# A change to a kernel

A Trainium2 kernel in raw Bass. Each change is traced through the code before it is run; then its result is given, and at the end why.

## The inputs

From the reference program:

~~~python
kernel_name = 'mk_rec_standalone_d1_rec_r8_c4a14f'
~~~

The reference program's inputs, by name, type and shape:

~~~text
r_edge_index: int32 [2, 125000]
r_cate_features: int32 [5, 125000]
L0_rec_cont_features: float32 [8, 125000]
L0_rec_node_emb: float32 [62500, 64]
L0_rec_cate_table: float32 [1250, 64]
L0_rec_Wc: float32 [320, 64]
L0_rec_bc: float32 [64]
L0_rec_ln1_g: float32 [64]
L0_rec_ln1_b: float32 [64]
L0_rec_bn_g: float32 [8]
L0_rec_bn_b: float32 [8]
L0_rec_Wq: float32 [8, 64]
L0_rec_bq: float32 [64]
L0_rec_ln2_g: float32 [64]
L0_rec_ln2_b: float32 [64]
L0_rec_Wm: float32 [128, 64]
L0_rec_bm: float32 [64]
L0_rec_ln3_g: float32 [64]
L0_rec_ln3_b: float32 [64]
L0_rec_Wf: float32 [192, 1]
L0_rec_bf: float32 [1]
~~~

## The kernel

This version passes the check below. Parts that the changes do not touch are left out, as marked.

~~~python
import concourse.bass as bass
from concourse import mybir
from contextlib import ExitStack
import numpy as np
N = 62500
D = 64
E = 125000
OFF = 1250
CATE = 5
CONT = 8
LAYERS = 3
EPS = 1e-5
P = 125
COLS = E // P
HI = N // P
HALF = COLS // 2
TOP = 8
ROUND = 2 * TOP
ROUNDS_MAX = -(-HALF // TOP)
RS = 12
LISTW = (ROUNDS_MAX + 1) * ROUND
FILL_SRC = -float(2 ** 25)
FILL_DST = -float(2 ** 25) + 65534.0
SB = 1000
TILES = SB // P
NSB = E // SB
BLK = 500
NB = SB // BLK
KT = OFF // P
NKT = CATE * KT
RING = 10
GR = 4
TB = BLK // P
PRIME = 1
GSTEP = 10
XROWS = 6 * CONT
XPARTS = ((0, 0), (0, 1), (0, 2), (1, 0), (1, 1), (2, 0))
F_MAX = 13
def rec_kernel(nc, src_e, dst_e, cate, cont, node_emb, tableT, Wc, bc, ln1_g, ln1_b, bn_g, bn_b,
               Wq6, partmask, bq, ln2_g, ln2_b, Wm, bm, ln3_g, ln3_b, Wf, bf, y):
    f32, bf16, f16, i32 = mybir.dt.float32, mybir.dt.bfloat16, mybir.dt.float16, mybir.dt.int32
    ALU, ACT, AX = mybir.AluOpType, mybir.ActivationFunctionType, mybir.AxisListType
    RMAX = bass.bass_isa.ReduceOp.max
    ds = bass.ds
    ctx = ExitStack()
    with ctx:
        def sb(name, shape, dt=f32):
            return ctx.enter_context(nc.sbuf_tensor(name, shape, dt))
        def sem(name):
            return ctx.enter_context(nc.semaphore(name))
        cate16_d = nc.dram_tensor("cate16_d", [NSB, CATE * SB], f16, kind="Internal").ap()
        cxp_d = [nc.dram_tensor(f"cxp{k}_d", [NSB, CONT * SB], bf16, kind="Internal").ap() for k in range(3)]
        u_d = [nc.dram_tensor(f"u{l}_d", [N, 4], f32, kind="Internal").ap() for l in range(LAYERS)]
        out_d = nc.dram_tensor("out_d", [N, 2], f32, kind="Internal").ap()
        yd_d = nc.dram_tensor("yd_d", [E, 1], f32, kind="Internal").ap()
        def views(area):
            at = [0]
            def take(shape, dt=f32):
                words = int(np.prod(shape[1:])) * (2 if dt in (f16, bf16) else 4) // 4
                v = area[0:shape[0], at[0]:at[0] + words]
                at[0] += words
                assert at[0] <= area.shape[1], (at[0], area.shape)
                if dt != f32:
                    v = v.bitcast(dt)
                if len(shape) > 2:
                    names = "abcd"[:len(shape) - 1]
                    v = v.rearrange(f"p ({' '.join(names)}) -> p {' '.join(names)}", **dict(zip(names, shape[1:])))
                return v
            return take
        wide = sb("wide", [128, 15500])
        take = views(wide)
        cont_f = take([P, CONT, SB])
        cate_i = take([P, CATE * SB], i32)
        cate_h = take([P, CATE * SB], f16)
        take = views(wide)
        take([P, CONT * SB])
        cont_part = take([P, CONT, SB], bf16)
        take = views(wide)
        tabT = take([D, OFF])
        Tf = take([P, KT, CATE, D])
        take = views(wide)
        onehot = [take([P, SB], f16) for _ in range(RING)]
        cate_b = [take([P, CATE, SB], f16) for _ in range(2)]
        lo_part = [take([D, BLK]) for _ in range(NB)]
        SD = [take([128, BLK]) for _ in range(NB)]
        R = [take([128, BLK]) for _ in range(NB)]
        cx = [take([XROWS, SB], bf16) for _ in range(2)]
        listmem = sb("listmem", [P, 5 * LISTW])
        take = views(listmem)
        col_key = take([P, 2, HALF])
        valid = take([P, COLS], i32)
        dst_f = take([P, COLS])
        packed = views(listmem)([P, 5, LISTW], i32)
        CH = 20
        NCH = HI // CH
        nodemem = sb("nodemem", [P, 2 * CH * D])
        take = views(nodemem)
        nchunk = [take([P, CH, D]) for _ in range(2)]
# ... lines 99 to 142 left out
        bstat = sb("bstat", [P, 4, CONT])
        sqj = sb("sqj", [P, SB])
        bnp = sb("bnp", [P, 2, CONT])
        onesm = sb("onesm", [P, P])
        pidx_i = sb("pidx_i", [P, 1], i32)
        pidx = sb("pidx", [P, 1])
        wc = sb("wc", [D, CATE, D])
        wsum = sb("wsum", [128, 8])
        T16 = sb("T16", [P, KT, CATE, 2 * D], f16)
        bcb = sb("bcb", [P, D])
        tmax = sb("tmax", [128, 2])
        sc_i = sb("sc_i", [128, 2], i32)
# ... lines 155 to 159 left out
        bqr = sb("bqr", [1, D])
        one1 = sb("one1", [1, 1])
        bqc = sb("bqc", [128, 1])
# ... lines 163 to 173 left out
        X = [[sb(f"X{q}{b}", [128, BLK]) for b in range(NB)] for q in range(2)]
        SQ = [sb(f"SQ{b}", [128, BLK]) for b in range(NB)]
        ZB = [sb(f"ZB{b}", [P, TB, D + 1]) for b in range(NB)]
        ZQ = [sb(f"ZQ{b}", [P, TB, D]) for b in range(NB)]
        var3 = sb("var3", [P, COLS])
        num3 = sb("num3", [P, COLS])
        bank = [ctx.enter_context(nc.psum_tensor(f"bank{k}", [128, 512], f32)) for k in range(8)]
        psA = [[bank[2 * q + b] for b in range(NB)] for q in range(2)]
        acc = [bank[4], bank[5]]
        psCV, psZ = bank[6], bank[7]
        psT, psX, psO, psS = [bank[0], bank[1]], [bank[2], bank[3]], [bank[4], bank[5]], bank[6]
        s_ends, s_cate, s_cont, s_par, s_tabT = sem("ends_loaded"), sem("cate_loaded"), sem("cont_loaded"), sem("params_loaded"), sem("tabT_loaded")
        s_w4 = sem("w4_loaded")
        s_nch = [sem(f"nodes_loaded{k}") for k in range(2)]
        s_iota, s_dve, s_id = sem("iotas_ready"), sem("dve_chain"), sem("ident_ready")
        s_xt, s_xs, s_xo = sem("nodes_transposed"), sem("nodesT_copied"), sem("nodes_projected")
        s_cmax, s_call, s_nr = sem("counts_ready"), sem("counts_reduced"), sem("rounds_ready")
        s_cateh, s_cxp, s_store = sem("cate16_ready"), sem("features_part_ready"), sem("scratch_stored")
        s_bs, s_bt, s_bsq, s_sqs, s_bv = sem("bn_sums"), sem("bn_totals"), sem("bn_centred"), sem("bn_squares"), sem("bn_sqrt")
        s_wc, s_tps, s_tev = sem("wc_ready"), sem("T_product"), sem("T_copied")
        s_tmax, s_tall, s_bqp, s_bqd = sem("tmax_ready"), sem("tmax_reduced"), sem("bq_ready"), sem("bq_column")
# ... lines 195 to 210 left out
        s_sslot, s_sg, s_sout = sem("src_slots_ready"), [sem("s_gathered0"), sem("s_gathered1")], sem("ys_copied")
        s_own = {e: sem(f"carries_waits_{e}") for e in ("dve", "pool", "sp", "pe")}
        t_cate = [sem(f"t_cate_loaded{q}") for q in range(2)]
        t_cx = [sem(f"t_cx_loaded{q}") for q in range(2)]
# ... lines 215 to 224 left out
        BACK = TOP + PRIME
        block = ctx.enter_context(nc.Block())
        def rows(v, n, parts):
            return v.rearrange("(o c) -> o c", o=1).broadcast_to([parts, n])
        NPAR = 17
        PASS_SB = RS + 2
        TAIL = 1 + len(passes) * PASS_SB
        def schedule(eng, body, between):
            body(0, 0, 0, prev=False)
            for n in range(len(passes)):
                i0 = 1 + n * PASS_SB
                with eng.Fori(0, RS // 2) as it:
                    body(2 * it + i0, 1, it + i0 // 2, graph=(n, 2 * it))
                    body(2 * it + (i0 + 1), 0, it + (i0 + 1) // 2, graph=(n, 2 * it + 1))
                between(n)
                body(i0 + RS, 1, (i0 + RS) // 2, nodes=n)
                body(i0 + RS + 1, 0, (i0 + RS + 1) // 2)
            with eng.Fori(0, (NSB - TAIL - 2) // 2) as it:
                body(2 * it + TAIL, 1, it + TAIL // 2)
                body(2 * it + (TAIL + 1), 0, it + (TAIL + 1) // 2)
            body(NSB - 2, 1, (NSB - 2) // 2)
            body(NSB - 1, 0, (NSB - 1) // 2, last=True)
        @block.sync
        def _(sp):
            sp.dma_start(cate_i, cate).then_inc(s_cate, 16)
            sp.dma_start(cont_f, cont.rearrange("s (c k) -> s c k", c=CONT)).then_inc(s_cont, 16)
            def par(dst, src):
                sp.dma_start(dst, src).then_inc(s_par, 16)
            par(wc[:, :, :], Wc.rearrange("d (c k) -> d c k", c=CATE))
            par(bcb[:, :], rows(bc, D, P))
            par(bnp[:, 0, :], rows(bn_g, CONT, P))
            par(bnp[:, 1, :], rows(bn_b, CONT, P))
            par(wq6[:, :], Wq6)
            par(pmask[:, :], partmask)
            par(bqr[:, :], rows(bq, D, 1))
            for k, (g, b) in enumerate(((ln1_g, ln1_b), (ln2_g, ln2_b))):
                par(g12[D * k:D * k + D, :], g.rearrange("(c o) -> c o", o=1))
                par(b12[D * k:D * k + D, :], b.rearrange("(c o) -> c o", o=1))
            par(wm[:, 0:D], Wm)
            for k, v in enumerate((ln3_g, ln3_b, Wf[2 * D:3 * D], bm)):
                par(v3[:, k, :], rows(v, D, 128))
            par(bfb[:, :], rows(bf, 1, P))
            sp.wait_ge(s_cateh, 1)
            sp.dma_start(cate16_d, cate_h).then_inc(s_store, 16)
            for k in range(3):
                sp.wait_ge(s_cxp, k + 1)
                sp.dma_start(cxp_d[k].rearrange("s (c k) -> s c k", c=CONT), cont_part).then_inc(s_store, 16)
            sp.wait_ge(s_store, 64)
            sp.dma_start(tabT, tableT).then_inc(s_tabT, 16)
            def load(i, q):
                sp.dma_start(cate_b[q],
                             cate16_d[ds(i, 1), :].broadcast_to([P, CATE * SB]).rearrange("p (c k) -> p c k", c=CATE)).then_inc(t_cate[q], 16)
                for g, (a, _) in enumerate(XPARTS):
                    sp.dma_start(cx[q][g * CONT:(g + 1) * CONT, :],
                                 cxp_d[a][ds(i, 1), :].rearrange("o (c k) -> (o c) k", c=CONT)).then_inc(t_cx[q], 16)
            sp.wait_ge(s_prep, 1)
            load(0, 0)
            load(1, 1)
            def body(i, q, u, prev=True, graph=None, nodes=None, last=False):
                if not prev or last:
                    return
                sp.wait_ge(t_oh, i * NKT)
                sp.sem_inc(s_own["sp"], 1)
                sp.wait_ge(t_C, i * NB)
                sp.sem_inc(s_own["sp"], 1)
                load(i + 1, 1 - q)
            schedule(sp, body, lambda n: None)
            sp.wait_ge(s_y, 1)
            sp.dma_start(y, ys[:, :]).then_inc(s_out, 16)
            sp.wait_ge(s_out, 16)
        @block.gpsimd
        def _(pool):
            G = nc.gpsimd
# ... lines 298 to 301 left out
            pool.wait_ge(s_id, 1)
            G.affine_select(out=ident[:, :], in_=ident[:, :], compare_op=ALU.not_equal, fill=1.0, base=0,
                            pattern=[[-1, P]], channel_multiplier=1).then_inc(s_id, 1)
            pool.wait_ge(s_cmax, 1)
            G.partition_all_reduce(call[:, :], cmax[:, :], P, RMAX).then_inc(s_call, 1)
            pool.wait_ge(s_tmax, 1)
            G.partition_all_reduce(tmax[:, 1:2], tmax[:, 0:1], 128, RMAX).then_inc(s_tall, 1)
            pool.wait_ge(s_nr, 1)
            rounds = pool.value_load(nround[0:1, 1:2], min_val=RS, max_val=ROUNDS_MAX)
            def gather(out, table, index, done):
                G.indirect_dma_start(out=out, out_offset=None, in_=table,
                                     in_offset=bass.IndirectOffsetOnAxis(index, 0)).then_inc(done, 16)
            for l in range(LAYERS):
                k = passes[l + 1]
                pool.wait_ge(s_umax, l + 1)
                G.partition_all_reduce(umax[:, 1:2], umax[:, 0:1], P, RMAX).then_inc(s_uall, 1)
                pool.wait_ge(s_utab, l + 1)
                pool.dma_start(u_d[l].rearrange("(p h) k -> p h k", p=P), utab).then_inc(s_ust, 16)
# ... lines 320 to 331 left out
            pool.wait_ge(s_outst, 16)
            pool.dma_start(dlast[:, :], out_d[N - 1:N, 1:2].broadcast_to([P, 1])).then_inc(s_dl, 16)
            G.memset(yd[:, :], 0.0).then_inc(s_ydf, 1)
            pool.wait_ge(s_dl, 16)
# ... lines 336 to 372 left out
            def src_out(c, q):
                pool.wait_ge(s_sg[q], (c - q) * (8 * GSTEP))
                pool.sem_inc(s_own["pool"], 1)
                G.tensor_copy(ys[:, ds((c - 2) * GSTEP, GSTEP)], gs[q][:, :, 0]).then_inc(s_sout, 1)
                pool.wait_ge(s_sout, c - 1)
                pool.sem_inc(s_own["pool"], 1)
            NSTEP = COLS // GSTEP
# ... lines 380 to 386 left out
        @block.tensor
        def _(pe):
            mm = nc.tensor.matmul
            for k in range(2):
                pe.wait_ge(s_bs, k + 1)
                mm(psS[0:P, 8 * k:8 * k + CONT], lhsT=onesm[:, :], rhs=bstat[:, k, :], start=True, stop=True).then_inc(s_bt, 1)
            pe.wait_ge(s_id, 2)
            pe.wait_ge(s_w4, 65)
            groups = [(c, g) for c in range(NCH) for g in range(0, CH // 2, 4)]
            def project(m):
                c, g = groups[m]
                npair = min(4, CH // 2 - g)
                pe.wait_ge(s_xs, m + 1)
                for t in range(npair):
                    hi2 = c * CH + 2 * (g + t)
                    o = psO[hi2 * 2 // 500]
                    last = mm(o[0:P, hi2 * 2 % 500:hi2 * 2 % 500 + 4], lhsT=xT[m % 2][:, t * P:(t + 1) * P], rhs=w4[:, :],
                              start=True, stop=True, skip_group_check=True)
                last.then_inc(s_xo, 1)
            for m, (c, g) in enumerate(groups):
                if g == 0:
                    pe.wait_ge(s_nch[c % 2], 16 * (c // 2 + 1))
                if m >= 2:
                    pe.wait_ge(s_xs, m - 1)
                for t in range(min(4, CH // 2 - g)):
                    last = nc.tensor.transpose(psX[m % 2][0:128, t * P:(t + 1) * P],
                                               nchunk[c % 2][:, 2 * (g + t):2 * (g + t) + 2, :].rearrange("p h d -> p (h d)"), ident[:, :])
                last.then_inc(s_xt, 1)
                if m:
                    project(m - 1)
            project(len(groups) - 1)
            pe.wait_ge(s_bqp, 1)
            mm(psS[D:2 * D, 16:17], lhsT=bqr[:, :], rhs=one1[:, :], start=True, stop=True).then_inc(s_bqd, 1)
            pe.wait_ge(s_wc, 1)
            pe.wait_ge(s_tabT, 16)
            for j in range(KT):
                if j >= 2:
                    pe.wait_ge(s_tev, j - 1)
                mm(psT[j % 2][0:P, 0:CATE * D], lhsT=tabT[:, j * P:(j + 1) * P], rhs=wc[:, :, :].rearrange("d c k -> d (c k)"),
                   start=True, stop=True).then_inc(s_tps, 1)
            pe.wait_ge(s_ready, 1)
            pe.wait_ge(s_nr, 1)
            rounds = pe.value_load(nround[0:1, 0:1], min_val=1, max_val=ROUNDS_MAX)
            pe.wait_ge(s_prep, 1)
            def zero_product(c, start):
                return mm(acc[c][0:P, 0:HI], lhsT=zero_l[:, :], rhs=iota16[:, :], start=start, stop=not start,
                          skip_group_check=True)
            def pass_start(n):
                if n:
                    pe.wait_ge(s_accz, n)
                for c in range(2):
                    zero_product(c, True)
# ... lines 439 to 450 left out
            def feature_product(i, q, u, b, prev):
# ... lines 452 to 458 left out
                mm(psCV[D:2 * D, 0:BLK], lhsT=wqx[:, :], rhs=cx[q][:, b * BLK:(b + 1) * BLK],
                   start=True, stop=True).then_inc(t_C, 1)
            def variances(i, b):
                pe.wait_ge(t_sq, i * NB + (b + 1))
                if b == 0:
                    pe.wait_ge(t_Cfree, i * NB + (NB + PRIME))
                else:
                    pe.wait_ge(t_ln, i * NB + (b + PRIME))
                mm(psCV[:, 0:BLK], lhsT=blockones[:, :], rhs=SQ[b][:, :], start=True, stop=True).then_inc(t_V, 1)
            def last_product(i, b):
                pe.wait_ge(t_R, i * NB + (b + 1 + PRIME))
# ... lines 470 to 473 left out
                last.then_inc(t_Z, 1)
            def body(i, q, u, prev=True, graph=None, nodes=None, last=False):
                if not prev:
                    pass_start(0)
                for kt in range(NKT):
                    c, j = kt // KT, kt % KT
                    pe.wait_ge(t_oh, i * NKT + (kt + 1))
                    for b in range(NB):
                        if kt == 0:
                            pe.wait_ge(t_Afree, i * NB + (b + 1))
                        ins = mm(psA[q][b][:, 0:BLK], lhsT=T16[:, j, c, :], rhs=onehot[kt % RING][:, b * BLK:(b + 1) * BLK],
                                 start=kt == 0, stop=kt == NKT - 1)
                        if kt == NKT - 1 and b == 0:
                            ins.then_inc(t_A, 1)
                    ins.then_inc(t_ohfree, 1)
                    if graph and kt % 3 == 2:
                        graph_tile(graph[0], graph[1], kt // 3)
                    if prev and kt in (6, 12):
                        variances(i - 1, int(kt == 12))
                    if kt in (18, 31):
                        feature_product(i, q, u, int(kt == 31), prev)
                    if prev and kt in (25, 34):
                        last_product(i - 1, int(kt == 34))
            def between(n):
                with pe.If(rounds > RS):
                    with pe.Fori(RS, rounds) as r:
                        for t in range(ROUND):
                            graph_tile(n, r, t)
                for c in range(2):
                    ins = zero_product(c, False)
                ins.then_inc(s_pass, 1)
                if n + 1 < len(passes):
                    pass_start(n + 1)
# ... lines 507 to 512 left out
        def _(act):
            A = nc.scalar.activation
            act.dma_start(ends[:, 0, :], src_e).then_inc(s_ends, 16)
            act.dma_start(ends[:, 1, :], dst_e).then_inc(s_ends, 16)
            act.wait_ge(s_w4, 1)
            for k in range(2):
                for c in range(2):
                    act.dma_start(w4[D * k:D * k + D, 2 * k + c:2 * k + c + 1],
                                  Wf[c * D:(c + 1) * D].rearrange("(d o) -> d o", o=1)).then_inc(s_w4, 16)
            for c in range(2):
                act.dma_start(nchunk[c], node_emb[:, c * CH * D:(c + 1) * CH * D].rearrange("p (c d) -> p c d", d=D)).then_inc(s_nch[c], 16)
            for c in range(CONT):
                act.wait_ge(s_bsq, c + 1)
                if c:
                    act.wait_ge(s_sqs, c)
                A(sqj[:, :], cont_f[:, c, :], ACT.Square, accum_out=bstat[:, 1, c:c + 1]).then_inc(s_sqs, 1)
            act.wait_ge(s_bv, 1)
            A(bstat[:, 3, :], bstat[:, 2, :], ACT.Sqrt).then_inc(s_bv, 1)
            per = -(-(CH // 2) // 4)
            for m in range(NCH * per):
                c, g = m // per, m % per
                w = min(4, CH // 2 - 4 * g) * P
                act.wait_ge(s_xt, m + 1)
                if m >= 2:
                    act.wait_ge(s_xo, m - 1)
                A(xT[m % 2][:, 0:w], psX[m % 2][:, 0:w], ACT.Copy).then_inc(s_xs, 1)
                if g == per - 1 and c + 2 < NCH:
                    act.dma_start(nchunk[c % 2], node_emb[:, (c + 2) * CH * D:(c + 3) * CH * D].rearrange("p (c d) -> p c d", d=D)).then_inc(s_nch[c % 2], 16)
            act.wait_ge(s_nr, 1)
            rounds = act.value_load(nround[0:1, 0:1], min_val=1, max_val=ROUNDS_MAX)
            act.wait_ge(s_prep, 1)
            def feature_evac(i, q, b, prev=True):
                act.wait_ge(t_C, i * NB + (b + 1))
                if prev:
                    act.wait_ge(t_xn, (i - 1) * NB + PRIME)
                A(X[q][b][D:2 * D, :], psCV[D:2 * D, 0:BLK], ACT.Identity, bias=bqc[D:2 * D, :]).then_inc(t_Cfree, 1)
            def lo_copy(i, q, b):
                if b == 0:
                    act.wait_ge(t_A, i + 1)
                else:
                    act.wait_ge(t_ohfree, i * NKT + (NKT + RING))
                act.wait_ge(t_x, i * NB + PRIME)
                A(lo_part[b], psA[q][b][D:2 * D, 0:BLK], ACT.Copy, scale=sc_i[0:D, 0:1].bitcast(f32)).then_inc(t_lo, 1)
            def square(i, q, b):
                act.wait_ge(t_x, i * NB + (b + 1 + PRIME))
                act.wait_ge(t_Cfree, i * NB + (b + 1 + PRIME))
                act.wait_ge(t_V, i * NB + PRIME)
                A(SQ[b][:, :], X[q][b][:, :], ACT.Square).then_inc(t_sq, 1)
            def rstd(i, b):
                act.wait_ge(t_V, i * NB + (b + 1 + PRIME))
                act.wait_ge(t_R, i * NB + PRIME)
                A(SD[b], psCV[:, 0:BLK], ACT.Ln, bias=eps[:, :]).then_inc(t_ln, 1)
                act.wait_ge(t_ln, i * NB + (b + 1 + PRIME))
                A(SD[b], SD[b], ACT.Exp, scale=-0.5).then_inc(t_sd, 1)
            def relu(i, b):
                act.wait_ge(t_xn, i * NB + (b + 1 + PRIME))
                act.wait_ge(t_Z, i * NB + PRIME)
                A(R[b], SD[b], ACT.Relu, scale=g12[:, :], bias=b12[:, :]).then_inc(t_R, 1)
            def last_square(i, b):
                act.wait_ge(t_zb, i * NB + (b + 1 + PRIME))
                act.wait_ge(t_red, i * NB + PRIME)
                A(ZQ[b][:, :, :], ZB[b][:, :, 0:D], ACT.Square).then_inc(t_zq, 1)
            def graph_tile(n, r, t):
                k = passes[n]
# ... lines 577 to 583 left out
                ins.then_inc(s_lo[k], 1)
            def body(i, q, u, prev=True, graph=None, nodes=None, last=False):
                if not prev:
                    feature_evac(i, q, 0, False)
                    feature_evac(i, q, 1, False)
                    return
                order = {0: lambda: lo_copy(i - 1, 1 - q, 0), 1: lambda: lo_copy(i - 1, 1 - q, 1),
                         2: lambda: square(i - 1, 1 - q, 0), 4: lambda: square(i - 1, 1 - q, 1),
                         8: lambda: rstd(i - 1, 0), 14: lambda: rstd(i - 1, 1),
                         19: lambda: feature_evac(i, q, 0), 21: lambda: relu(i - 1, 0), 28: lambda: relu(i - 1, 1),
                         32: lambda: feature_evac(i, q, 1), 40: lambda: last_square(i - 1, 0), 46: lambda: last_square(i - 1, 1)}
                for kt in range(NKT):
                    if kt in order:
                        order[kt]()
                    if graph and graph[0] and kt % 3 == 2 and kt < 3 * ROUND:
                        graph_tile(graph[0], graph[1], kt // 3)
                    if nodes == 0 and kt == 8:
                        act.wait_ge(s_degm, 1)
                        A(degm[:, :], degm[:, :], ACT.Sqrt).then_inc(s_degs, 1)
            def between(n):
                if n:
                    with act.If(rounds > RS):
                        with act.Fori(RS, rounds) as r:
                            for t in range(ROUND):
                                graph_tile(n, r, t)
# ... lines 609 to 619 left out
        def _(dve):
            V = nc.vector
            chain = [0]
            def link(ins):
                chain[0] += 1
                ins.then_inc(s_dve, 1)
                dve.wait_ge(s_dve, chain[0])
            V.memset(w4[:, :], 0.0).then_inc(s_w4, 1)
            V.memset(onesm[:, :], 1.0)
            for x in primed:
                dve.sem_inc(x, PRIME)
            dve.sem_inc(t_ohfree, RING)
            dve.sem_inc(t_Afree, 2 * NB)
            for k in passes:
                dve.sem_inc(s_ohu[k], GR)
                dve.sem_inc(s_hi[k], PRIME)
            for k in passes[1:]:
                dve.sem_inc(s_lo[k], BACK)
            dve.wait_ge(s_cate, 16)
            V.tensor_copy(cate_h, cate_i).then_inc(s_cateh, 1)
            dve.wait_ge(s_cont, 16)
            V.tensor_reduce(bstat[:, 0, :], cont_f, AX.X, ALU.add).then_inc(s_bs, 1)
            dve.wait_ge(s_bt, 1)
            link(V.tensor_scalar(bstat[:, 0, :], psS[0:P, 0:CONT], 1.0 / E, None, ALU.mult))
            for c in range(CONT):
                V.tensor_scalar(cont_f[:, c, :], cont_f[:, c, :], bstat[:, 0, c:c + 1], None, ALU.subtract).then_inc(s_bsq, 1)
            dve.wait_ge(s_iota, 3)
            V.tensor_copy(pidx[:, :], pidx_i[:, :])
# ... lines 648 to 655 left out
            link(V.tensor_reduce(cnt[:, :], valid.rearrange("p (h c) -> p h c", h=2), AX.X, ALU.add))
            V.tensor_reduce(cmax[:, :], cnt[:, :], AX.X, ALU.max).then_inc(s_cmax, 1)
            flat = "p h c -> p (h c)"
            V.memset(keys[:, 0, :, :], FILL_SRC)
# ... lines 660 to 665 left out
            dve.wait_ge(s_call, 1)
            link(V.tensor_scalar(nround[:, 2:3], call[:, :], float(TOP - 1), float(TOP), ALU.add, ALU.max))
            link(V.tensor_scalar(nround[:, 0:1], nround[:, 2:3], 3, None, ALU.arith_shift_right))
            V.tensor_scalar(nround[:, 1:2], nround[:, 0:1], float(RS), None, ALU.max).then_inc(s_nr, 1)
            dve.wait_ge(s_nr, 1)
            rounds = dve.value_load(nround[0:1, 0:1], min_val=1, max_val=ROUNDS_MAX)
            dve.wait_ge(s_sqs, CONT)
            dve.sem_inc(s_bs, 1)
            dve.wait_ge(s_bt, 2)
            V.tensor_scalar(bstat[:, 2, :], psS[0:P, 8:8 + CONT], 1.0 / E, EPS, ALU.mult, ALU.add).then_inc(s_bv, 1)
            dve.wait_ge(s_bv, 2)
            link(V.reciprocal(bstat[:, 3, :], bstat[:, 3, :]))
            dve.wait_ge(s_par, 16 * NPAR)
            link(V.tensor_tensor(bnp[:, 0, :], bnp[:, 0, :], bstat[:, 3, :], ALU.mult))
            for c in range(CONT):
                ins = V.tensor_scalar(cont_f[:, c, :], cont_f[:, c, :], bnp[:, 0, c:c + 1], bnp[:, 1, c:c + 1], ALU.mult, ALU.add)
            link(ins)
            link(V.tensor_copy(cont_part, cont_f))
            dve.sem_inc(s_cxp, 1)
            def centre(w, parts, n):
                m = wsum[0:parts, 0:1]
                link(V.tensor_reduce(m, w, AX.X, ALU.add))
                link(V.tensor_scalar(m, m, 1.0 / n, None, ALU.mult))
                link(V.tensor_scalar(w, w, m, None, ALU.subtract))
            m5 = wsum[0:D, 0:CATE]
            link(V.tensor_reduce(m5, wc[:, :, :], AX.X, ALU.add))
            link(V.tensor_scalar(m5, m5, 1.0 / D, None, ALU.mult))
            link(V.tensor_tensor(wc[:, :, :], wc[:, :, :],
                                 m5.rearrange("p (c o) -> p c o", o=1).broadcast_to([D, CATE, D]), ALU.subtract))
            dve.sem_inc(s_wc, 1)
            V.memset(one1[:, :], 1.0)
            centre(bqr[:, :], 1, D)
            dve.sem_inc(s_bqp, 1)
            link(V.tensor_tensor(cont_f, cont_f, cont_part, ALU.subtract))
            dve.wait_ge(s_store, 32)
            link(V.tensor_copy(cont_part, cont_f))
            dve.sem_inc(s_cxp, 1)
            centre(bcb[:, :], P, D)
            centre(wm[:, 0:D], 128, D)
            centre(wq6[:, :], XROWS, D)
            link(V.tensor_copy(wqp[:, 0, :], wq6[:, :]))
            link(V.tensor_tensor(wq6[:, :], wq6[:, :], wqp[:, 0, :], ALU.subtract))
            link(V.tensor_copy(wqp[:, 1, :], wq6[:, :]))
            link(V.tensor_tensor(wqp[:, 2, :], wq6[:, :], wqp[:, 1, :], ALU.subtract))
            link(V.tensor_scalar(wqr[:, :], wqp[:, 0, :], pmask[:, 0:1], None, ALU.mult))
            link(V.scalar_tensor_tensor(wqr[:, :], wqp[:, 1, :], pmask[:, 1:2], wqr[:, :], ALU.mult, ALU.add))
# ... lines 712 to 716 left out
            link(V.tensor_tensor(cont_f, cont_f, cont_part, ALU.subtract))
            dve.wait_ge(s_store, 48)
            link(V.tensor_copy(cont_part, cont_f))
            dve.sem_inc(s_cxp, 1)
# ... lines 721 to 724 left out
            centre(brow[:, 0:D], P, D)
            link(V.tensor_tensor(wtmp[0:P, :], brow[:, 0:D], gw[0:P, :], ALU.mult))
            link(V.tensor_reduce(brow[:, D:D + 1], wtmp[0:P, :], AX.X, ALU.add))
            link(V.tensor_tensor(wtmp[0:P, :], v3[0:P, 1, :], v3[0:P, 2, :], ALU.mult))
            link(V.tensor_reduce(k0[:, 0:1], wtmp[0:P, :], AX.X, ALU.add))
            link(V.tensor_tensor(k0[:, 1:2], k0[:, 0:1], bfb[:, :], ALU.add))
            dve.wait_ge(s_bqd, 1)
            V.tensor_copy(bqc[D:2 * D, :], psS[D:2 * D, 16:17])
            def power_scale(bits, top):
                link(V.tensor_scalar(bits[:, 0:1], top.bitcast(i32), 0x7F800000, None, ALU.bitwise_and))
                link(V.tensor_scalar(bits[:, 0:1], bits[:, 0:1], -float(F_MAX * 2 ** 23), float(2 ** 23), ALU.add, ALU.max))
                link(V.tensor_scalar(bits[:, 1:2], bits[:, 0:1], -1.0, 254.0 * 2 ** 23, ALU.mult, ALU.add))
            link(V.memset(tmax[:, :], 0.0))
            for j in range(KT):
                dve.wait_ge(s_tps, j + 1)
                V.tensor_copy(Tf[:, j, :, :], psT[j % 2][0:P, 0:CATE * D].rearrange("p (c d) -> p c d", c=CATE)).then_inc(s_tev, 1)
            dve.wait_ge(s_tev, KT)
            link(V.memset(Tf[0:1, 0, :, :], 0.0))
            link(V.tensor_tensor(Tf[:, :, 0, :], Tf[:, :, 0, :],
                                 bcb[:, :].rearrange("p (o d) -> p o d", o=1).broadcast_to([P, KT, D]), ALU.add))
            V.tensor_reduce(tmax[0:P, 0:1], Tf, AX.XYZ, ALU.max, apply_absolute_value=True).then_inc(s_tmax, 1)
            dve.wait_ge(s_xo, NCH * -(-(CH // 2) // 4))
            for c in range(2):
                link(V.tensor_copy(xnode[:, :, c * (HI // 2):(c + 1) * (HI // 2)],
                                   psO[c][0:P, 0:HI].rearrange("p (h a) -> p a h", a=2)))
            dve.wait_ge(s_tall, 1)
            power_scale(sc_i, tmax[:, 1:2])
            Tv = Tf.rearrange("p j c d -> p (j c) d")
            T16v = T16[:, :, :, :].rearrange("p j c d -> p (j c) d")
            link(V.tensor_scalar(Tv, Tv, sc_i[0:P, 1:2].bitcast(f32), None, ALU.mult))
            link(V.tensor_copy(T16v[:, :, 0:D], Tv))
            link(V.tensor_tensor(T16v[:, :, D:2 * D], Tv, T16v[:, :, 0:D], ALU.subtract))
            dve.wait_ge(s_store, 64)
            dve.sem_inc(s_prep, 1)
            PACK_STEPS = 22
            MAGIC = 1.5 * 2 ** 23
            def pack_round(r):
                n = [0]
                def done(ins):
                    n[0] += 1
                    ins.then_inc(s_ext, 1)
                def wait():
                    dve.wait_ge(s_ext, r * PACK_STEPS + (n[0] + PRIME))
                def step(ins):
                    done(ins)
                    wait()
# ... lines 771 to 818 left out
            def node_steps(n):
# ... lines 820 to 822 left out
                def first():
                    dve.wait_ge(s_pass, n + 1)
                    if n == 0:
                        V.tensor_scalar(degm[:, :], acc[0][0:P, 0:HI], 1.0, None, ALU.max).then_inc(s_degm, 1)
                        V.tensor_scalar(dis[:, :], acc[0][0:P, 0:HI], 0.0, None, ALU.is_gt).then_inc(s_accz, 1)
                    else:
# ... lines 829 to 838 left out
                    def inverse():
                        dve.wait_ge(s_degs, 1)
                        link(V.reciprocal(degm[:, :], degm[:, :]))
# ... lines 842 to 846 left out
                if n < LAYERS:
                    add(lambda: link(V.tensor_tensor(un[:, :, :], src[:, :, :], both(dis), ALU.mult)))
                    add(lambda: V.tensor_reduce(umax[:, 0:1], un[:, :, :], AX.XY, ALU.max, apply_absolute_value=True).then_inc(s_umax, 1))
                    for _ in range(8):
                        add(lambda: None)
                    def scale():
                        dve.wait_ge(s_uall, n + 1)
                        power_scale(us_i, umax[:, 1:2])
                        if n:
                            dve.wait_ge(s_ust, 16 * n)
# ... lines 857 to 864 left out
                    def out():
                        dve.wait_ge(s_ust, 16 * LAYERS)
                        V.tensor_copy(otab.rearrange("p h a -> p a h"), outn[:, :, :]).then_inc(s_outt, 1)
                    add(out)
                return steps
            def shift(q, count):
                dve.wait_ge(t_cate[q], count)
                V.tensor_scalar(cate_b[q], cate_b[q], pidx[:, 0:1], None, ALU.subtract).then_inc(t_cm, 1)
            def add_parts(i, q, b):
                dve.wait_ge(t_lo, i * NB + (b + 1))
                V.scalar_tensor_tensor(X[q][b][0:D, :], psA[q][b][0:D, 0:BLK], sc_i[0:D, 0:1].bitcast(f32),
                                       lo_part[b], ALU.mult, ALU.add).then_inc(t_x, 1)
            def free_bank(i, b):
                dve.wait_ge(t_x, i * NB + (b + 1 + PRIME))
                dve.sem_inc(t_Afree, 1)
            def normalise(i, q, b):
                dve.wait_ge(t_sd, i * NB + (b + 1 + PRIME))
                V.tensor_tensor(SD[b], X[q][b][:, :], SD[b], ALU.mult).then_inc(t_xn, 1)
            def last_bias(i, b):
                dve.wait_ge(t_Z, i * NB + (b + 1 + PRIME))
                dve.wait_ge(t_zq, i * NB + PRIME)
                V.tensor_tensor(ZB[b][:, :, :], psZ[0:P, 0:TB * (D + 1)].rearrange("p (t d) -> p t d", t=TB),
                                brow[:, :].rearrange("p (o d) -> p o d", o=1).broadcast_to([P, TB, D + 1]), ALU.add).then_inc(t_zb, 1)
            def last_numerator(i, b):
                dve.wait_ge(t_zb, i * NB + (b + 1 + PRIME))
                V.tensor_copy(num3[:, ds(i * TILES + b * TB, TB)], ZB[b][:, :, D])
            def last_variance(i, b):
                dve.wait_ge(t_zq, i * NB + (b + 1 + PRIME))
                V.tensor_reduce(var3[:, ds(i * TILES + b * TB, TB)], ZQ[b][:, :, :], AX.X, ALU.add).then_inc(t_red, 1)
            def body(i, q, u, prev=True, graph=None, nodes=None, last=False):
                if not prev:
                    shift(0, 16)
                if graph and graph[0] == 0:
                    pack_round(graph[1])
                order = {}
                if prev:
                    j, p = i - 1, 1 - q
                    order = {1: lambda: add_parts(j, p, 0), 2: lambda: free_bank(j, 0), 3: lambda: add_parts(j, p, 1),
                             4: lambda: free_bank(j, 1),
                             18: lambda: normalise(j, p, 0), 23: lambda: normalise(j, p, 1),
                             35: lambda: last_bias(j, 0), 36: lambda: last_numerator(j, 0),
                             43: lambda: last_bias(j, 1), 44: lambda: last_numerator(j, 1),
                             45: lambda: last_variance(j, 0), 49: lambda: last_variance(j, 1)}
                steps = node_steps(nodes) if nodes is not None else []
                dve.wait_ge(t_cm, i + 1)
                for kt in range(NKT):
                    c, jj = kt // KT, kt % KT
                    dve.wait_ge(t_ohfree, i * NKT + (kt + 1))
                    V.tensor_scalar(onehot[kt % RING], cate_b[q][:, c, :], float(P * jj), None, ALU.is_equal).then_inc(t_oh, 1)
                    if kt in order:
                        order[kt]()
                    if graph and kt % 3 == 0 and kt < 3 * ROUND:
                        graph_tile(graph[0], graph[1], kt // 3)
                    if kt >= 5 and kt - 5 < len(steps):
                        steps[kt - 5]()
                    if kt == 40 and not last:
                        shift(1 - q, (u + (2 if q else 1)) * 16)
            def between(n):
                with dve.If(rounds > RS):
                    with dve.Fori(RS, rounds) as r:
                        if n == 0:
                            pack_round(r)
                        for t in range(ROUND):
                            graph_tile(n, r, t)
# ... lines 929 to 942 left out
def kernel(**inputs):
# ... lines 944 to 964 left out
    for name, x in arrays.items():
        args.append(nc.dram_tensor(f"in_{name}", x.shape, _mybir.dt.from_np(x.dtype), kind="ExternalInput").ap())
    args.append(nc.dram_tensor("out_y", (P, COLS), _mybir.dt.float32, kind="ExternalOutput").ap())
# ... lines 968 to 971 left out
~~~

## The check

Each version is built for the chip and then run in the instruction-level simulator with its race detector on. The run must end, and the outputs must be finite and agree with the reference within bounds. A version can fail by a data race, a semaphore race, a deadlock, NaN or inf, wrong values, a read of memory that it has not written, or a refusal by the build. The simulator fills memory that was never written with NaN and refuses most reads of bytes that still belong to an earlier tile.

## Change 1, to the kernel above

~~~diff
--- before.py
+++ after.py
@@ -35,6 +35,7 @@
 GSTEP = 10
 XROWS = 6 * CONT
 XPARTS = ((0, 0), (0, 1), (0, 2), (1, 0), (1, 1), (2, 0))
+BN_CHUNKS = (6, 11)
 F_MAX = 13
 def rec_kernel(nc, src_e, dst_e, cate, cont, node_emb, tableT, Wc, bc, ln1_g, ln1_b, bn_g, bn_b,
                Wq6, partmask, bq, ln2_g, ln2_b, Wm, bm, ln3_g, ln3_b, Wf, bf, y):
@@ -76,9 +77,6 @@
         take([P, CONT * SB])
         cont_part = take([P, CONT, SB], bf16)
         take = views(wide)
-        tabT = take([D, OFF])
-        Tf = take([P, KT, CATE, D])
-        take = views(wide)
         onehot = [take([P, SB], f16) for _ in range(RING)]
         cate_b = [take([P, CATE, SB], f16) for _ in range(2)]
         lo_part = [take([D, BLK]) for _ in range(NB)]
@@ -86,6 +84,9 @@
         R = [take([128, BLK]) for _ in range(NB)]
         cx = [take([XROWS, SB], bf16) for _ in range(2)]
         listmem = sb("listmem", [P, 5 * LISTW])
+        take = views(listmem)
+        tabT = take([D, OFF])
+        Tf = take([P, KT, CATE, D])
         take = views(listmem)
         col_key = take([P, 2, HALF])
         valid = take([P, COLS], i32)
@@ -181,9 +182,9 @@
         psA = [[bank[2 * q + b] for b in range(NB)] for q in range(2)]
         acc = [bank[4], bank[5]]
         psCV, psZ = bank[6], bank[7]
-        psT, psX, psO, psS = [bank[0], bank[1]], [bank[2], bank[3]], [bank[4], bank[5]], bank[6]
+        psT, psX, psO, psS, psB = [bank[0], bank[1]], [bank[2], bank[3]], [bank[4], bank[5]], bank[6], bank[7]
         s_ends, s_cate, s_cont, s_par, s_tabT = sem("ends_loaded"), sem("cate_loaded"), sem("cont_loaded"), sem("params_loaded"), sem("tabT_loaded")
-        s_w4 = sem("w4_loaded")
+        s_w4, s_first = sem("w4_loaded"), sem("wc_bc_loaded")
         s_nch = [sem(f"nodes_loaded{k}") for k in range(2)]
         s_iota, s_dve, s_id = sem("iotas_ready"), sem("dve_chain"), sem("ident_ready")
         s_xt, s_xs, s_xo = sem("nodes_transposed"), sem("nodesT_copied"), sem("nodes_projected")
@@ -226,7 +227,7 @@
         block = ctx.enter_context(nc.Block())
         def rows(v, n, parts):
             return v.rearrange("(o c) -> o c", o=1).broadcast_to([parts, n])
-        NPAR = 17
+        NPAR = 15
         PASS_SB = RS + 2
         TAIL = 1 + len(passes) * PASS_SB
         def schedule(eng, body, between):
@@ -246,12 +247,13 @@
             body(NSB - 1, 0, (NSB - 1) // 2, last=True)
         @block.sync
         def _(sp):
+            sp.dma_start(wc[:, :, :], Wc.rearrange("d (c k) -> d c k", c=CATE)).then_inc(s_first, 16)
+            sp.dma_start(bcb[:, :], rows(bc, D, P)).then_inc(s_first, 16)
+            sp.dma_start(tabT, tableT).then_inc(s_tabT, 16)
             sp.dma_start(cate_i, cate).then_inc(s_cate, 16)
             sp.dma_start(cont_f, cont.rearrange("s (c k) -> s c k", c=CONT)).then_inc(s_cont, 16)
             def par(dst, src):
                 sp.dma_start(dst, src).then_inc(s_par, 16)
-            par(wc[:, :, :], Wc.rearrange("d (c k) -> d c k", c=CATE))
-            par(bcb[:, :], rows(bc, D, P))
             par(bnp[:, 0, :], rows(bn_g, CONT, P))
             par(bnp[:, 1, :], rows(bn_b, CONT, P))
             par(wq6[:, :], Wq6)
@@ -269,8 +271,6 @@
             for k in range(3):
                 sp.wait_ge(s_cxp, k + 1)
                 sp.dma_start(cxp_d[k].rearrange("s (c k) -> s c k", c=CONT), cont_part).then_inc(s_store, 16)
-            sp.wait_ge(s_store, 64)
-            sp.dma_start(tabT, tableT).then_inc(s_tabT, 16)
             def load(i, q):
                 sp.dma_start(cate_b[q],
                              cate16_d[ds(i, 1), :].broadcast_to([P, CATE * SB]).rearrange("p (c k) -> p c k", c=CATE)).then_inc(t_cate[q], 16)
@@ -302,10 +302,10 @@
             pool.wait_ge(s_id, 1)
             G.affine_select(out=ident[:, :], in_=ident[:, :], compare_op=ALU.not_equal, fill=1.0, base=0,
                             pattern=[[-1, P]], channel_multiplier=1).then_inc(s_id, 1)
+            pool.wait_ge(s_tmax, 1)
+            G.partition_all_reduce(tmax[:, 1:2], tmax[:, 0:1], 128, RMAX).then_inc(s_tall, 1)
             pool.wait_ge(s_cmax, 1)
             G.partition_all_reduce(call[:, :], cmax[:, :], P, RMAX).then_inc(s_call, 1)
-            pool.wait_ge(s_tmax, 1)
-            G.partition_all_reduce(tmax[:, 1:2], tmax[:, 0:1], 128, RMAX).then_inc(s_tall, 1)
             pool.wait_ge(s_nr, 1)
             rounds = pool.value_load(nround[0:1, 1:2], min_val=RS, max_val=ROUNDS_MAX)
             def gather(out, table, index, done):
@@ -387,23 +387,35 @@
         @block.tensor
         def _(pe):
             mm = nc.tensor.matmul
-            for k in range(2):
-                pe.wait_ge(s_bs, k + 1)
-                mm(psS[0:P, 8 * k:8 * k + CONT], lhsT=onesm[:, :], rhs=bstat[:, k, :], start=True, stop=True).then_inc(s_bt, 1)
+            pe.wait_ge(s_wc, 1)
+            pe.wait_ge(s_tabT, 16)
+            for j in range(KT):
+                if j >= 2:
+                    pe.wait_ge(s_tev, j - 1)
+                mm(psT[j % 2][0:P, 0:CATE * D], lhsT=tabT[:, j * P:(j + 1) * P], rhs=wc[:, :, :].rearrange("d c k -> d (c k)"),
+                   start=True, stop=True).then_inc(s_tps, 1)
             pe.wait_ge(s_id, 2)
             pe.wait_ge(s_w4, 65)
             groups = [(c, g) for c in range(NCH) for g in range(0, CH // 2, 4)]
             def project(m):
                 c, g = groups[m]
-                npair = min(4, CH // 2 - g)
                 pe.wait_ge(s_xs, m + 1)
-                for t in range(npair):
+                for t in range(min(4, CH // 2 - g)):
                     hi2 = c * CH + 2 * (g + t)
                     o = psO[hi2 * 2 // 500]
                     last = mm(o[0:P, hi2 * 2 % 500:hi2 * 2 % 500 + 4], lhsT=xT[m % 2][:, t * P:(t + 1) * P], rhs=w4[:, :],
                               start=True, stop=True, skip_group_check=True)
                 last.then_inc(s_xo, 1)
+            def bn_total(k):
+                pe.wait_ge(s_bs, k + 1)
+                mm(psS[0:P, 8 * k:8 * k + CONT], lhsT=onesm[:, :], rhs=bstat[:, k, :], start=True, stop=True).then_inc(s_bt, 1)
             for m, (c, g) in enumerate(groups):
+                if (c, g) == (BN_CHUNKS[0], 0):
+                    bn_total(0)
+                if (c, g) == (BN_CHUNKS[1], 0):
+                    bn_total(1)
+                    pe.wait_ge(s_bqp, 1)
+                    mm(psB[D:2 * D, 0:1], lhsT=bqr[:, :], rhs=one1[:, :], start=True, stop=True).then_inc(s_bqd, 1)
                 if g == 0:
                     pe.wait_ge(s_nch[c % 2], 16 * (c // 2 + 1))
                 if m >= 2:
@@ -415,15 +427,6 @@
                 if m:
                     project(m - 1)
             project(len(groups) - 1)
-            pe.wait_ge(s_bqp, 1)
-            mm(psS[D:2 * D, 16:17], lhsT=bqr[:, :], rhs=one1[:, :], start=True, stop=True).then_inc(s_bqd, 1)
-            pe.wait_ge(s_wc, 1)
-            pe.wait_ge(s_tabT, 16)
-            for j in range(KT):
-                if j >= 2:
-                    pe.wait_ge(s_tev, j - 1)
-                mm(psT[j % 2][0:P, 0:CATE * D], lhsT=tabT[:, j * P:(j + 1) * P], rhs=wc[:, :, :].rearrange("d c k -> d (c k)"),
-                   start=True, stop=True).then_inc(s_tps, 1)
             pe.wait_ge(s_ready, 1)
             pe.wait_ge(s_nr, 1)
             rounds = pe.value_load(nround[0:1, 0:1], min_val=1, max_val=ROUNDS_MAX)
@@ -521,23 +524,26 @@
                                   Wf[c * D:(c + 1) * D].rearrange("(d o) -> d o", o=1)).then_inc(s_w4, 16)
             for c in range(2):
                 act.dma_start(nchunk[c], node_emb[:, c * CH * D:(c + 1) * CH * D].rearrange("p (c d) -> p c d", d=D)).then_inc(s_nch[c], 16)
-            for c in range(CONT):
-                act.wait_ge(s_bsq, c + 1)
-                if c:
-                    act.wait_ge(s_sqs, c)
-                A(sqj[:, :], cont_f[:, c, :], ACT.Square, accum_out=bstat[:, 1, c:c + 1]).then_inc(s_sqs, 1)
-            act.wait_ge(s_bv, 1)
-            A(bstat[:, 3, :], bstat[:, 2, :], ACT.Sqrt).then_inc(s_bv, 1)
             per = -(-(CH // 2) // 4)
             for m in range(NCH * per):
                 c, g = m // per, m % per
                 w = min(4, CH // 2 - 4 * g) * P
+                if (c, g) == (BN_CHUNKS[0] + 1, 0):
+                    for f in range(CONT):
+                        act.wait_ge(s_bsq, f + 1)
+                        if f:
+                            act.wait_ge(s_sqs, f)
+                        A(sqj[:, :], cont_f[:, f, :], ACT.Square, accum_out=bstat[:, 1, f:f + 1]).then_inc(s_sqs, 1)
                 act.wait_ge(s_xt, m + 1)
                 if m >= 2:
                     act.wait_ge(s_xo, m - 1)
                 A(xT[m % 2][:, 0:w], psX[m % 2][:, 0:w], ACT.Copy).then_inc(s_xs, 1)
                 if g == per - 1 and c + 2 < NCH:
                     act.dma_start(nchunk[c % 2], node_emb[:, (c + 2) * CH * D:(c + 3) * CH * D].rearrange("p (c d) -> p c d", d=D)).then_inc(s_nch[c % 2], 16)
+                if (c, g) == (BN_CHUNKS[1], per - 1):
+                    act.wait_ge(s_bv, 1)
+                    A(bstat[:, 3, :], bstat[:, 2, :], ACT.Sqrt).then_inc(s_bv, 1)
+            nc.scalar.preload_act_table_set("natural_log_exp_and_others")
             act.wait_ge(s_nr, 1)
             rounds = act.value_load(nround[0:1, 0:1], min_val=1, max_val=ROUNDS_MAX)
             act.wait_ge(s_prep, 1)
@@ -600,6 +606,7 @@
                     if nodes == 0 and kt == 8:
                         act.wait_ge(s_degm, 1)
                         A(degm[:, :], degm[:, :], ACT.Sqrt).then_inc(s_degs, 1)
+                        nc.scalar.preload_act_table_set("natural_log_exp_and_others")
             def between(n):
                 if n:
                     with act.If(rounds > RS):
@@ -635,8 +642,41 @@
                 dve.sem_inc(s_hi[k], PRIME)
             for k in passes[1:]:
                 dve.sem_inc(s_lo[k], BACK)
+            def centre(w, parts, n):
+                m = wsum[0:parts, 0:1]
+                link(V.tensor_reduce(m, w, AX.X, ALU.add))
+                link(V.tensor_scalar(m, m, 1.0 / n, None, ALU.mult))
+                link(V.tensor_scalar(w, w, m, None, ALU.subtract))
+            def power_scale(bits, top):
+                link(V.tensor_scalar(bits[:, 0:1], top.bitcast(i32), 0x7F800000, None, ALU.bitwise_and))
+                link(V.tensor_scalar(bits[:, 0:1], bits[:, 0:1], -float(F_MAX * 2 ** 23), float(2 ** 23), ALU.add, ALU.max))
+                link(V.tensor_scalar(bits[:, 1:2], bits[:, 0:1], -1.0, 254.0 * 2 ** 23, ALU.mult, ALU.add))
+            dve.wait_ge(s_first, 32)
+            m5 = wsum[0:D, 0:CATE]
+            link(V.tensor_reduce(m5, wc[:, :, :], AX.X, ALU.add))
+            link(V.tensor_scalar(m5, m5, 1.0 / D, None, ALU.mult))
+            link(V.tensor_tensor(wc[:, :, :], wc[:, :, :],
+                                 m5.rearrange("p (c o) -> p c o", o=1).broadcast_to([D, CATE, D]), ALU.subtract))
+            dve.sem_inc(s_wc, 1)
+            centre(bcb[:, :], P, D)
+            link(V.memset(tmax[:, :], 0.0))
+            for j in range(KT):
+                dve.wait_ge(s_tps, j + 1)
+                V.tensor_copy(Tf[:, j, :, :], psT[j % 2][0:P, 0:CATE * D].rearrange("p (c d) -> p c d", c=CATE)).then_inc(s_tev, 1)
+            dve.wait_ge(s_tev, KT)
+            link(V.memset(Tf[0:1, 0, :, :], 0.0))
+            link(V.tensor_tensor(Tf[:, :, 0, :], Tf[:, :, 0, :],
+                                 bcb[:, :].rearrange("p (o d) -> p o d", o=1).broadcast_to([P, KT, D]), ALU.add))
+            V.tensor_reduce(tmax[0:P, 0:1], Tf, AX.XYZ, ALU.max, apply_absolute_value=True).then_inc(s_tmax, 1)
             dve.wait_ge(s_cate, 16)
             V.tensor_copy(cate_h, cate_i).then_inc(s_cateh, 1)
+            dve.wait_ge(s_tall, 1)
+            power_scale(sc_i, tmax[:, 1:2])
+            Tv = Tf.rearrange("p j c d -> p (j c) d")
+            T16v = T16[:, :, :, :].rearrange("p j c d -> p (j c) d")
+            link(V.tensor_scalar(Tv, Tv, sc_i[0:P, 1:2].bitcast(f32), None, ALU.mult))
+            link(V.tensor_copy(T16v[:, :, 0:D], Tv))
+            link(V.tensor_tensor(T16v[:, :, D:2 * D], Tv, T16v[:, :, 0:D], ALU.subtract))
             dve.wait_ge(s_cont, 16)
             V.tensor_reduce(bstat[:, 0, :], cont_f, AX.X, ALU.add).then_inc(s_bs, 1)
             dve.wait_ge(s_bt, 1)
@@ -669,38 +709,26 @@
             V.tensor_scalar(nround[:, 1:2], nround[:, 0:1], float(RS), None, ALU.max).then_inc(s_nr, 1)
             dve.wait_ge(s_nr, 1)
             rounds = dve.value_load(nround[0:1, 0:1], min_val=1, max_val=ROUNDS_MAX)
+            dve.wait_ge(s_par, 16 * NPAR)
+            V.memset(one1[:, :], 1.0)
+            centre(bqr[:, :], 1, D)
+            dve.sem_inc(s_bqp, 1)
             dve.wait_ge(s_sqs, CONT)
             dve.sem_inc(s_bs, 1)
             dve.wait_ge(s_bt, 2)
             V.tensor_scalar(bstat[:, 2, :], psS[0:P, 8:8 + CONT], 1.0 / E, EPS, ALU.mult, ALU.add).then_inc(s_bv, 1)
             dve.wait_ge(s_bv, 2)
             link(V.reciprocal(bstat[:, 3, :], bstat[:, 3, :]))
-            dve.wait_ge(s_par, 16 * NPAR)
             link(V.tensor_tensor(bnp[:, 0, :], bnp[:, 0, :], bstat[:, 3, :], ALU.mult))
             for c in range(CONT):
                 ins = V.tensor_scalar(cont_f[:, c, :], cont_f[:, c, :], bnp[:, 0, c:c + 1], bnp[:, 1, c:c + 1], ALU.mult, ALU.add)
             link(ins)
             link(V.tensor_copy(cont_part, cont_f))
             dve.sem_inc(s_cxp, 1)
-            def centre(w, parts, n):
-                m = wsum[0:parts, 0:1]
-                link(V.tensor_reduce(m, w, AX.X, ALU.add))
-                link(V.tensor_scalar(m, m, 1.0 / n, None, ALU.mult))
-                link(V.tensor_scalar(w, w, m, None, ALU.subtract))
-            m5 = wsum[0:D, 0:CATE]
-            link(V.tensor_reduce(m5, wc[:, :, :], AX.X, ALU.add))
-            link(V.tensor_scalar(m5, m5, 1.0 / D, None, ALU.mult))
-            link(V.tensor_tensor(wc[:, :, :], wc[:, :, :],
-                                 m5.rearrange("p (c o) -> p c o", o=1).broadcast_to([D, CATE, D]), ALU.subtract))
-            dve.sem_inc(s_wc, 1)
-            V.memset(one1[:, :], 1.0)
-            centre(bqr[:, :], 1, D)
-            dve.sem_inc(s_bqp, 1)
             link(V.tensor_tensor(cont_f, cont_f, cont_part, ALU.subtract))
             dve.wait_ge(s_store, 32)
             link(V.tensor_copy(cont_part, cont_f))
             dve.sem_inc(s_cxp, 1)
-            centre(bcb[:, :], P, D)
             centre(wm[:, 0:D], 128, D)
             centre(wq6[:, :], XROWS, D)
             link(V.tensor_copy(wqp[:, 0, :], wq6[:, :]))
@@ -729,31 +757,11 @@
             link(V.tensor_reduce(k0[:, 0:1], wtmp[0:P, :], AX.X, ALU.add))
             link(V.tensor_tensor(k0[:, 1:2], k0[:, 0:1], bfb[:, :], ALU.add))
             dve.wait_ge(s_bqd, 1)
-            V.tensor_copy(bqc[D:2 * D, :], psS[D:2 * D, 16:17])
-            def power_scale(bits, top):
-                link(V.tensor_scalar(bits[:, 0:1], top.bitcast(i32), 0x7F800000, None, ALU.bitwise_and))
-                link(V.tensor_scalar(bits[:, 0:1], bits[:, 0:1], -float(F_MAX * 2 ** 23), float(2 ** 23), ALU.add, ALU.max))
-                link(V.tensor_scalar(bits[:, 1:2], bits[:, 0:1], -1.0, 254.0 * 2 ** 23, ALU.mult, ALU.add))
-            link(V.memset(tmax[:, :], 0.0))
-            for j in range(KT):
-                dve.wait_ge(s_tps, j + 1)
-                V.tensor_copy(Tf[:, j, :, :], psT[j % 2][0:P, 0:CATE * D].rearrange("p (c d) -> p c d", c=CATE)).then_inc(s_tev, 1)
-            dve.wait_ge(s_tev, KT)
-            link(V.memset(Tf[0:1, 0, :, :], 0.0))
-            link(V.tensor_tensor(Tf[:, :, 0, :], Tf[:, :, 0, :],
-                                 bcb[:, :].rearrange("p (o d) -> p o d", o=1).broadcast_to([P, KT, D]), ALU.add))
-            V.tensor_reduce(tmax[0:P, 0:1], Tf, AX.XYZ, ALU.max, apply_absolute_value=True).then_inc(s_tmax, 1)
+            V.tensor_copy(bqc[D:2 * D, :], psB[D:2 * D, 0:1])
             dve.wait_ge(s_xo, NCH * -(-(CH // 2) // 4))
             for c in range(2):
                 link(V.tensor_copy(xnode[:, :, c * (HI // 2):(c + 1) * (HI // 2)],
                                    psO[c][0:P, 0:HI].rearrange("p (h a) -> p a h", a=2)))
-            dve.wait_ge(s_tall, 1)
-            power_scale(sc_i, tmax[:, 1:2])
-            Tv = Tf.rearrange("p j c d -> p (j c) d")
-            T16v = T16[:, :, :, :].rearrange("p j c d -> p (j c) d")
-            link(V.tensor_scalar(Tv, Tv, sc_i[0:P, 1:2].bitcast(f32), None, ALU.mult))
-            link(V.tensor_copy(T16v[:, :, 0:D], Tv))
-            link(V.tensor_tensor(T16v[:, :, D:2 * D], Tv, T16v[:, :, 0:D], ALU.subtract))
             dve.wait_ge(s_store, 64)
             dve.sem_inc(s_prep, 1)
             PACK_STEPS = 22
~~~

### Trace

1. The hunks, in order.
- `BN_CHUNKS = (6, 11)` is a new constant.
- `tabT` and `Tf` move from `wide` to `listmem`.
- `psB` names `bank[7]`; `s_first` is a new semaphore; `NPAR` goes from 17 to 15.
- SP issues `wc`, `bcb` (on `s_first`) and `tabT` first, and loses the late `tabT` load and its `s_store` wait.
- Pool reduces `tmax` before `cmax`.
- PE runs the table products first, then the node groups with `bn_total(0)`, `bn_total(1)` and the `bqr` product inside.
- ACT puts the squares and the Sqrt inside the node loop and adds two table preloads.
- DVE moves `centre`, `power_scale`, the `wc` centring, `Tf` and `T16` to the front; `one1`/`bqr` move before the `s_sqs` wait; `bqc` reads `psB`.

2. Does the new view fit? `ROUNDS_MAX` = ceil(500/8) = 63, so `LISTW` = 64*16 = 1024 and `listmem` has 5120 words. `tabT` takes words 0..1249 and `Tf` 10*5*64 = 3200, ending at 4450. `take`'s assertion holds, and no allocation grows apart from a semaphore.

3. Who else uses these bytes? `col_key` is words 0..999, `valid` 1000..1999, `dst_f` 2000..2999, and `packed` the whole area. The printed reader of `valid` is the DVE `cnt` reduction, after `dve.wait_ge(s_iota, 3)`. DVE finishes `link(V.tensor_tensor(T16v[:, :, D:2 * D], ...))` before that, and `link` waits for completion. PE's `tabT` reads finished earlier still: DVE passed `s_tps` = 10. DVE writes to `valid`, `dst_f` and `packed` therefore follow every use of `tabT` and `Tf`.

4. Who writes `col_key`? Its writer is not printed; Pool's opening lines 298 to 301 and DVE's 648 to 655 are left out. If a Pool iota fills it at the start, it would meet the `tabT` DMA unordered. If DVE forms it after `s_iota`, step 3 orders it. The printed lines do not decide this, so it stays a risk and not a finding.

5. The loads. `s_first` receives two increments of 16, and `dve.wait_ge(s_first, 32)` needs both, which is the full count the Trainium skill's DMA page asks for. `s_tabT` has one DMA and PE waits for 16. The remaining `par` calls are `bnp` 2, `wq6`, `pmask`, `bqr` 3, `g12`/`b12` 4, `wm` 1, `v3` 4, `bfb` 1: 15, matching 240. DVE waits for that before `centre(bqr...)` and before `bnp`.

6. Table phase. DVE centres `wc` through links, then `sem_inc(s_wc, 1)`. PE waits for `s_wc` and `s_tabT`, then writes banks 0 and 1 at j = 0, 1. At j = 2 it waits `s_tev` >= 1, so DVE has left bank 0; at j = 9 it waits for 8, so bank 1 is free of j = 7. DVE waits `s_tps` j+1 before each read. `dve.wait_ge(s_tev, KT)` covers all copies before the row memset. `tmax` is zeroed under a link, its first P rows reduced, and `s_tmax` releases Pool. `bcb` is centred before its use.

7. Does Pool's new order stall? Pool needs `s_tmax`, which DVE gives after products that depend on neither `cmax` nor the node loop. DVE waits `s_tall` before it reaches `cmax`, and Pool now serves `tmax` first. The old Pool order would have stalled here; the swapped order closes it.

8. Node loop. `NCH` = 25 and three groups per chunk give 75 groups. The first trip, m = 0, waits only for the first chunk and writes bank 2; m = 2 waits `s_xs` >= 1. At m = 18 PE waits `s_bs` >= 1; DVE supplies it after T16 and the cont load. ACT still serves m = 17 and below, so nothing is circular. ACT at m = 21 waits `s_bsq` 1..8; DVE gives these after `s_bt` = 1, already issued at m = 18.

9. At m = 33 PE waits `s_bs` >= 2 and `s_bqp`. DVE raises `s_bqp` before `dve.wait_ge(s_sqs, CONT)`, and ACT completed the eight squares before m = 21's copy. DVE on the way needs `s_call`, which Pool gives without PE. After `bn_total(1)`, DVE raises `s_bv` to 1. ACT waits for it only after m = 35's copy, whose transposes follow `bn_total(1)`. Sqrt makes it 2 and DVE proceeds. The last, m = 74, ends at `project(74)`, so `s_xo` reaches 75 = 25*3, the DVE wait. No cycle.

10. PSUM in this phase. `bn_total(1)` writes bank 6 after the linked DVE read of the first totals; its own read follows `s_bt` 2. The `bqr` product writes `psB[64:128, 0:1]`, a legal column tile, with `one1` and `bqr` finished before `s_bqp`. DVE reads bank 7 after `s_bqd`. Could `psZ` overwrite it first? The main loop on PE waits `s_prep`, which DVE raises after the `bqc` copy and two linked copies. Closed. Bank 4/5 reads follow all projections, and `zero_product` follows `s_prep`.

11. ACT data. `sqj` rewrites are separated by `act.wait_ge(s_sqs, f)`. DVE next rewrites `cont_f` only after `s_bv` = 2, behind all squares. The preloads change the active table set; `natural_log_exp_and_others` is a set the Trainium skill names, holding exp and ln. The first comes after the Sqrt, the second after the `degm` Sqrt; other functions in the loop are cheap fillers, and the build loads a set where one is needed. Whether the builder accepts the method is not decided by the printed lines.

12. `wide` without `tabT`. `cont_part` (words 8000..11999) overlaps `cate_i` (8000..12999); its first write follows the `cate_h` conversion by many links on DVE. `cate_h` at 13000 is untouched until its store is done. The removed SP wait for `s_store` 64 is still replaced for the loop by `dve.wait_ge(s_store, 64)` before `s_prep`, on which SP's `load(0, 0)` waits. `xT` and other tensors are declared in omitted lines, so an alias there cannot be judged.

13. Weighing. The riskiest access is the early `tabT` DMA into `listmem`: the linked T16 writes before `s_iota` close it against the DVE users, while `col_key`'s writer is unseen and keeps a data race as the leading alternative. The counts and the cross-engine order close on the printed lines. The forecast is a pass, with moderate confidence.

Verdict before the run: it passes the check (chance of passing: 57 in 100).

### Result

The version passed the check.

## Why change 1 passed

A near version failed with a data race:

~~~text
PsumBankConflict: PSUM bank conflict (core 0): DVE READ(bank6) and the earlier PE WRITE(bank6) both use PSUM bank 6, partitions 64-95, and nothing orders them: the earlier instruction is PE instruction #231 and engine DVE is only synchronized with PE instructions through #230.
Prior Instruction I-1583 :  PE Matmult wait:S[bq_ready]>=1 out=[dt.float32@bank6_set+32784:[[512, 64], [1, 1]]] in=[dt.float32@one1_set:[[1, 1], [1, 1]], dt.float32@bqr_set:[[64, 1], [1, 64]]] start_tensor_calc=True stop_tensor_calc=True tile_size=(32, 64) tile_position=(0, 64)  update:S[bq_column]++1
[cut]
~~~

From that version to this one:

~~~diff
--- before.py
+++ after.py
@@ -183,5 +183,5 @@
         acc = [bank[4], bank[5]]
         psCV, psZ = bank[6], bank[7]
-        psT, psX, psO, psS = [bank[0], bank[1]], [bank[2], bank[3]], [bank[4], bank[5]], bank[6]
+        psT, psX, psO, psS, psB = [bank[0], bank[1]], [bank[2], bank[3]], [bank[4], bank[5]], bank[6], bank[7]
         s_ends, s_cate, s_cont, s_par, s_tabT = sem("ends_loaded"), sem("cate_loaded"), sem("cont_loaded"), sem("params_loaded"), sem("tabT_loaded")
         s_w4, s_first = sem("w4_loaded"), sem("wc_bc_loaded")
@@ -416,5 +416,5 @@
                     bn_total(1)
                     pe.wait_ge(s_bqp, 1)
-                    mm(psS[D:2 * D, 16:17], lhsT=bqr[:, :], rhs=one1[:, :], start=True, stop=True).then_inc(s_bqd, 1)
+                    mm(psB[D:2 * D, 0:1], lhsT=bqr[:, :], rhs=one1[:, :], start=True, stop=True).then_inc(s_bqd, 1)
                 if g == 0:
                     pe.wait_ge(s_nch[c % 2], 16 * (c // 2 + 1))
@@ -758,5 +758,5 @@
             link(V.tensor_tensor(k0[:, 1:2], k0[:, 0:1], bfb[:, :], ALU.add))
             dve.wait_ge(s_bqd, 1)
-            V.tensor_copy(bqc[D:2 * D, :], psS[D:2 * D, 16:17])
+            V.tensor_copy(bqc[D:2 * D, :], psB[D:2 * D, 0:1])
             dve.wait_ge(s_xo, NCH * -(-(CH // 2) // 4))
             for c in range(2):
~~~

The easiest place to break was the `bqr` product on PE. It now stands directly behind `bn_total(1)`. DVE reads the totals with `V.tensor_scalar(bstat[:, 2, :], psS[0:P, 8:8 + CONT], ...)` after only `dve.wait_ge(s_bt, 2)`, which `bn_total(1)` meets. The next PE matmul may therefore be running during that read.

In the near version it wrote `psS[D:2 * D, 16:17]`, bank 6, partitions 64 to 127. The message says so: the DVE read of bank 6 is "only synchronized with PE instructions through #230", and the writer is #231, the matmul with `wait:S[bq_ready]>=1`. Disjoint columns do not help: by the message and the PSUM skill page, bank and quadrant decide.

`psB = bank[7]` removes the shared bank. The `bqc` copy then reads `psB` after `s_bqd`, and `psZ`, also bank 7, cannot be written before PE passes `s_prep`, which DVE raises after that copy.

The kernel before the change kept the product in bank 6 safely because DVE raised `s_bqp` after the `s_bt` 2 read and many links. The change raises it before `dve.wait_ge(s_sqs, CONT)`, so that order is lost.

On a chip. No chip run of this version is shown, and a pass in the simulator leaves that open.

The trace in hindsight. The forecast was right. Step 10 carried it, by placing the product in bank 7 and closing `psZ` with `s_prep`. It missed the decisive contrast: bank 6 would race with the DVE read after `s_bt` 2. Step 9 even noted that `s_bqp` comes before the `s_sqs` wait without drawing this.

Step 9, "which Pool gives without PE", is false: Pool first waits `s_tmax`, which needs PE's ten table products, by then done. Step 9, "ACT completed the eight squares before m = 21's copy", overstates: ACT waits for seven; DVE's `s_sqs` wait covers the eighth.

The pass answers, for this run, the doubts on `col_key`, the preload call and `xT`. Steps 3, 4 and 12 leaned on left-out lines.

To carry over. When a PE product is moved next to another that shares its PSUM bank, and its gating semaphore is raised earlier, check whether the other engine's read of that bank is still ordered against the second product, whatever the columns.
